# A change to a kernel

A Trainium2 kernel in Tile for eight cores. Each change is traced through the code before it is run; then its result is given, and at the end why.

## The inputs

From the reference program:

~~~python
kernel_name = 'mk_prb_d1_jaxref_r4_4ffff2'
~~~

The reference program's inputs, by name, type and shape, before any split over the cores:

~~~text
L0_attn_x: bfloat16 [16, 512, 256]
L0_attn_log_lambda: bfloat16 [64]
L0_attn_B_w: bfloat16 [64, 256]
L0_attn_C_w: bfloat16 [256, 64]
L0_attn_D_skip: bfloat16 [256]
L0_attn_ssm_norm_w: bfloat16 [256]
L0_attn_ffn_norm_w: bfloat16 [256]
L0_attn_w1: bfloat16 [688, 256]
L0_attn_w2: bfloat16 [256, 688]
L0_attn_w3: bfloat16 [688, 256]
L0_ffn_gate_w: bfloat16 [32, 256]
L0_ffn_gate_bias: bfloat16 [32]
L0_ffn_w_gate: bfloat16 [32, 128, 256]
L0_ffn_w_up: bfloat16 [32, 128, 256]
L0_ffn_w_down: bfloat16 [32, 256, 128]
L0_ffn_sh_gate: bfloat16 [256, 256]
L0_ffn_sh_up: bfloat16 [256, 256]
L0_ffn_sh_down: bfloat16 [256, 256]
~~~

## The kernel

This version passes the check below. Lines that stand in the diff are not repeated here, as marked.

~~~python
# ... lines 1 to 3 stand in the diff
BF = mybir.dt.bfloat16
F32 = mybir.dt.float32
ALU = mybir.AluOpType
ACT = mybir.ActivationFunctionType
AX = mybir.AxisListType
P = 128
D = 256
# ... lines 11 to 75 stand in the diff
        wdv = i["ffn_w_down"].rearrange("e h i -> (e h) i")
        NW = 8
        EW = NE // NW
# ... lines 79 to 320 stand in the diff
~~~

## The check

Each version is built for the chip and then run in the instruction-level simulator with its race detector on. The run must end, and the outputs must be finite and agree with the reference within bounds. A version can fail by a data race, a semaphore race, a deadlock, NaN or inf, wrong values, a read of memory that it has not written, or a refusal by the build. The simulator fills memory that was never written with NaN and refuses most reads of bytes that still belong to an earlier tile. Tile gives a tile its slot at its first write; tiles of one tag take their slots in the order in which the code first writes them, while other ready work may be reordered; a deadlock over slots is found when the kernel is built.

## Change 1, to the kernel above

~~~diff
--- before.py
+++ after.py
@@ -1,3 +1,4 @@
+import contextlib
 import concourse.bass as bass
 from concourse import mybir
 from concourse.masks import make_identity
@@ -11,65 +12,65 @@
 NE = 32
 FF = 688
 NJ = 8
-BLOCKS = [(0, 4), (4, 2), (6, 2)]
+BLOCKS = [(0, 4), (4, 3), (7, 1)]
 CORES = ("core_a", "core_b", "hbm")
+GROUP = [list(range(8))]
 def input_shard_spec():
     return {"L0_attn_x": (CORES, None, None)}
 def kernel(tc, ins, outs):
     nc = tc.nc
-    v, s, g, pe = nc.vector, nc.scalar, nc.gpsimd, nc.tensor
+    v, s, g, pe, sp = nc.vector, nc.scalar, nc.gpsimd, nc.tensor, nc.sync
     i = {k.replace("L0_", ""): a[tuple([slice(None)] * len(a.shape))] for k, a in ins.items()}
     out = outs[0][:, :, :].flatten_outer_dims()
     x = i["attn_x"].flatten_outer_dims()
-    import contextlib
     with contextlib.ExitStack() as st:
         const = st.enter_context(tc.sbuf_pool(name="const", bufs=1))
         wp = st.enter_context(tc.sbuf_pool(name="weights", bufs=1))
         act = st.enter_context(tc.sbuf_pool(name="act", bufs=1))
-        tmp = st.enter_context(tc.sbuf_pool(name="tmp", bufs=2))
+        tmp = st.enter_context(tc.sbuf_pool(name="tmp", bufs=3))
         work = st.enter_context(tc.sbuf_pool(name="work", bufs=4))
+        apool = st.enter_context(tc.sbuf_pool(name="apool", bufs=12))
+        cbp = st.enter_context(tc.sbuf_pool(name="cbp", bufs=9))
         dram = st.enter_context(tc.tile_pool(name="dram", bufs=1, space=bass.MemoryType.DRAM))
         pacc = st.enter_context(tc.psum_pool(name="pacc", bufs=1))
         pgu = st.enter_context(tc.psum_pool(name="pgu", bufs=4))
         psm = st.enter_context(tc.psum_pool(name="psm", bufs=2))
-        xT = act.tile([P, 2, 1024], BF, name="xT")
         x_sb = act.tile([P, NJ, D], BF, name="x_sb")
         xv = x.rearrange("(j p) d -> p j d", p=P)
-        s.dma_start(out=x_sb[:, 0:4, :], in_=xv[:, 0:4, :])
-        s.dma_start(out=x_sb[:, 4:8, :], in_=xv[:, 4:8, :])
-        nc.sync.dma_start_transpose(out=xT[:], in_=x)
-        gT = wp.tile([P, 2, NE], BF, name="gT")
-        nc.sync.dma_start_transpose(out=gT[:], in_=i["ffn_gate_w"])
-        BwT = wp.tile([P, 2, 64], BF, name="BwT")
-        nc.sync.dma_start_transpose(out=BwT[:], in_=i["attn_B_w"])
-        Cw = wp.tile([P, 2, 128], BF, name="Cw")
-        cv = i["attn_C_w"].rearrange("(c p) n -> p c n", p=P)
-        g.dma_start(out=Cw[:, :, 0:64], in_=cv)
-        g.dma_start(out=Cw[:, :, 64:128], in_=cv)
-        lam = const.tile([P, 1], BF, name="lam")
-        llv = i["attn_log_lambda"].rearrange("(n o) -> n o", o=1)
-        g.dma_start(out=lam[0:64, :], in_=llv)
-        g.dma_start(out=lam[64:128, :], in_=llv)
-        ssw = const.tile([P, 2], BF, name="ssw")
-        g.dma_start(out=ssw[:], in_=i["attn_ssm_norm_w"].rearrange("(c p) -> p c", p=P))
-        ffw = const.tile([P, 2], BF, name="ffw")
-        g.dma_start(out=ffw[:], in_=i["attn_ffn_norm_w"].rearrange("(c p) -> p c", p=P))
-        bias = const.tile([P, NE], BF, name="bias")
-        g.dma_start(out=bias[:], in_=i["ffn_gate_bias"].rearrange("(o e) -> o e", o=1).to_broadcast([P, NE]))
-        dsk = const.tile([P, D], BF, name="dsk")
-        g.dma_start(out=dsk[:], in_=i["attn_D_skip"].rearrange("(o e) -> o e", o=1).to_broadcast([P, D]))
-        ssb = const.tile([P, D], BF, name="ssb")
-        g.dma_start(out=ssb[:], in_=i["attn_ssm_norm_w"].rearrange("(o e) -> o e", o=1).to_broadcast([P, D]))
-        w2r = wp.tile([P, 2, 48], BF, name="w2r")
-        g.dma_start(out=w2r[:], in_=i["attn_w2"].rearrange("(c p) f -> p c f", p=P)[:, :, 640:688])
+        sp.dma_start(out=x_sb[:, 0:2, :], in_=xv[:, 0:2, :])
+        s.dma_start(out=x_sb[:, 2:4, :], in_=xv[:, 2:4, :])
         shg = wp.tile([P, 2, 256], BF, name="shg")
         shu = wp.tile([P, 2, 256], BF, name="shu")
         shd = wp.tile([P, 2, 256], BF, name="shd")
-        nc.sync.dma_start_transpose(out=shg[:], in_=i["ffn_sh_gate"])
-        nc.sync.dma_start_transpose(out=shu[:], in_=i["ffn_sh_up"])
-        nc.sync.dma_start_transpose(out=shd[:], in_=i["ffn_sh_down"])
-        w1T = wp.tile([P, 2, FF], BF, name="w1T")
-        w3T = wp.tile([P, 2, FF], BF, name="w3T")
+        gT = wp.tile([P, 2, NE], BF, name="gT")
+        xT = act.tile([P, 2, 1024], BF, name="xT")
+        BwT = wp.tile([P, 2, 64], BF, name="BwT")
+        sp.dma_start_transpose(out=shg[:], in_=i["ffn_sh_gate"])
+        sp.dma_start_transpose(out=shu[:], in_=i["ffn_sh_up"])
+        sp.dma_start_transpose(out=xT[:], in_=x)
+        sp.dma_start_transpose(out=gT[:], in_=i["ffn_gate_w"])
+        s.dma_start(out=x_sb[:, 4:8, :], in_=xv[:, 4:8, :])
+        sp.dma_start_transpose(out=shd[:], in_=i["ffn_sh_down"])
+        ident = const.tile([P, P], BF, name="ident")
+        make_identity(nc, ident[:])
+        ones = const.tile([P, 512], BF, name="ones")
+        v.memset(ones[:], 1.0)
+        mhalf = const.tile([P, 4], F32, name="mhalf")
+        v.memset(mhalf[:], -0.5)
+        warm = const.tile([P, 1], F32, name="warm")
+        s.activation(out=warm[:], in_=ones[:, 0:1], func=ACT.Silu)
+        lam = const.tile([64, 1], BF, name="lam")
+        bias = const.tile([P, NE], BF, name="bias")
+        g.dma_start(out=bias[:], in_=i["ffn_gate_bias"].rearrange("(o e) -> o e", o=1).to_broadcast([P, NE]))
+        ssw = const.tile([P, 2], BF, name="ssw")
+        ffw = const.tile([P, 2], BF, name="ffw")
+        dsk = const.tile([P, D], BF, name="dsk")
+        ssb = const.tile([P, D], BF, name="ssb")
+        Cw = wp.tile([P, 2, 64], BF, name="Cw")
+        w2r = wp.tile([P, 2, 48], BF, name="w2r")
+        FP = 6 * P
+        w1T = wp.tile([P, 2, FP], BF, name="w1T")
+        w3T = wp.tile([P, 2, FP], BF, name="w3T")
         w2T = wp.tile([P, 6, D], BF, name="w2T")
         wgv = i["ffn_w_gate"].rearrange("e i h -> (e i) h")
         wuv = i["ffn_w_up"].rearrange("e i h -> (e i) h")
@@ -79,242 +80,338 @@
         wg, wu, wd = [], [], []
         for k in range(NW):
             a = wp.tile([P, 2, EW * P], BF, name=f"wg{k}")
-            nc.sync.dma_start_transpose(out=a[:], in_=wgv[k * EW * P:(k + 1) * EW * P, :])
+            sp.dma_start_transpose(out=a[:], in_=wgv[k * EW * P:(k + 1) * EW * P, :])
             b = wp.tile([P, 2, EW * P], BF, name=f"wu{k}")
-            nc.sync.dma_start_transpose(out=b[:], in_=wuv[k * EW * P:(k + 1) * EW * P, :])
+            sp.dma_start_transpose(out=b[:], in_=wuv[k * EW * P:(k + 1) * EW * P, :])
             c = wp.tile([P, 1, EW * D], BF, name=f"wd{k}")
-            nc.sync.dma_start_transpose(out=c[:], in_=wdv[k * EW * D:(k + 1) * EW * D, :])
+            sp.dma_start_transpose(out=c[:], in_=wdv[k * EW * D:(k + 1) * EW * D, :])
             wg.append(a)
             wu.append(b)
             wd.append(c)
             if k == 0:
-                nc.sync.dma_start_transpose(out=w1T[:], in_=i["attn_w1"])
-                nc.sync.dma_start_transpose(out=w3T[:], in_=i["attn_w3"])
-                nc.sync.dma_start_transpose(out=w2T[:, 0:5, :], in_=i["attn_w2"][:, 0:640])
-        ident = const.tile([P, P], BF, name="ident")
-        make_identity(nc, ident[:])
-        ones = const.tile([P, P], BF, name="ones")
-        v.memset(ones[:], 1.0)
-        mhalf = const.tile([P, NJ], F32, name="mhalf")
-        v.memset(mhalf[:], -0.5)
-        def rsqrt(o, a, eps):
-            t = tmp.tile([P, NJ], F32, name="rs")
-            v.tensor_scalar_add(t[:], a, eps)
-            g.tensor_tensor(out=o, in0=t[:], in1=mhalf[:], op=ALU.pow)
+                sp.dma_start_transpose(out=BwT[:], in_=i["attn_B_w"])
+        sp.dma_start_transpose(out=w1T[:, :, 0:FF], in_=i["attn_w1"])
+        sp.dma_start_transpose(out=w3T[:, :, 0:FF], in_=i["attn_w3"])
+        sp.dma_start_transpose(out=w2T[:, 0:5, :], in_=i["attn_w2"][:, 0:640])
+        wps = psm.tile([P, 512], F32, name="wps", tag="sm")
+        for k in range(8):
+            pe.matmul(wps[:], lhsT=ones[:, 0:P], rhs=ones[:], start=True, stop=True)
         mv = const.tile([P, NJ, 2], F32, name="mv")
-        for j in range(NJ):
-            bs = tmp.tile([P, 6], F32, name="bs")
-            v.bn_stats(out=bs[:], in_=x_sb[:, j, :])
-            v.bn_aggr(out=mv[:, j, :], in_=bs[:])
-        mean = mv[:, :, 0]
-        var = mv[:, :, 1]
         rstd = const.tile([P, NJ], F32, name="rstd")
-        rsqrt(rstd[:], var, 1e-5)
+        ve = const.tile([P, NJ], F32, name="ve")
+        xn = act.tile([P, NJ, D], BF, name="xn")
+        xnT = act.tile([P, 2, 1024], BF, name="xnT")
+        def ln(j0, n):
+            for j in range(j0, j0 + n):
+                bs = tmp.tile([P, 6], F32, name="bs")
+                v.bn_stats(out=bs[:], in_=x_sb[:, j, :])
+                v.bn_aggr(out=mv[:, j, :], in_=bs[:])
+            js = slice(j0, j0 + n)
+            v.tensor_scalar_add(ve[:, js], mv[:, js, 1], 1e-5)
+            g.tensor_tensor(out=rstd[:, js], in0=ve[:, js], in1=mhalf[:, 0:n], op=ALU.pow)
+            for j in range(j0, j0 + n):
+                v.tensor_scalar(out=xn[:, j, :], in0=x_sb[:, j, :], scalar1=mv[:, j, 0:1], scalar2=rstd[:, j:j + 1],
+                                op0=ALU.subtract, op1=ALU.mult)
+        def transposed(dst, src, j0, n, scale=None):
+            pt = psm.tile([P, 2, n, P], BF, name="pt", tag="sm")
+            for k in range(n):
+                for c in range(2):
+                    pe.transpose(pt[:, c, k, :], src[:, j0 + k, c * P:(c + 1) * P], ident[:])
+            for c in range(2):
+                d = dst[:, c, j0 * P:(j0 + n) * P]
+                sv = pt[:, c, :, :].rearrange("p a b -> p (a b)")
+                if scale is not None:
+                    s.activation(out=d, in_=sv, func=ACT.Copy, scale=scale[:, c:c + 1])
+                elif c == 0 or j0 >= 4:
+                    s.copy(out=d, in_=sv)
+                else:
+                    v.tensor_copy(d, sv)
+        ln(0, 2)
+        ln(2, 2)
+        transposed(xnT, xn, 0, 2)
+        transposed(xnT, xn, 2, 2)
+        wsum = const.tile([P, NE], F32, name="wsum")
+        bias5 = const.tile([P, NE], F32, name="bias5")
+        v.tensor_scalar_add(bias5[:], bias[:], 0.5)
+        cd = [dram.tile([NE, 512], BF, name=f"cd{h}") for h in range(2)]
+        BIG = 1e30
+        sh3 = [P, 4, NE]
+        def b3(a, n):
+            return a.unsqueeze(2).to_broadcast([P, 4, n])
+        def e3(a):
+            return a.unsqueeze(1).to_broadcast(sh3)
+        def route_steps(h):
+            js = slice(4 * h, 4 * h + 4)
+            R = {}
+            def t(name, shape, dt=F32):
+                R[name] = act.tile(shape, dt, name=f"{name}{h}", tag=f"r_{name}")
+                return R[name]
+            def s1():
+                if h == 0:
+                    ws = psm.tile([P, NE], F32, name="ws", tag="sm")
+                    for c in range(2):
+                        pe.matmul(ws[:], lhsT=ones[:, 0:P], rhs=gT[:, c, :], start=(c == 0), stop=(c == 1))
+                    v.tensor_copy(wsum[:], ws[:])
+                lg = psm.tile(sh3, F32, name="lg", tag="sm")
+                for k in range(4):
+                    j = 4 * h + k
+                    for c in range(2):
+                        pe.matmul(lg[:, k, :], lhsT=xT[:, c, j * P:(j + 1) * P], rhs=gT[:, c, :], start=(c == 0), stop=(c == 1))
+                mw = t("mw", sh3)
+                g.tensor_tensor(out=mw[:], in0=e3(wsum[:]), in1=b3(mv[:, js, 0], NE), op=ALU.mult)
+                v.tensor_tensor(out=mw[:], in0=lg[:], in1=mw[:], op=ALU.subtract)
+                v.tensor_tensor(out=mw[:], in0=mw[:], in1=b3(rstd[:, js], NE), op=ALU.mult)
+                th = t("th", sh3)
+                s.activation(out=th[:], in_=mw[:], func=ACT.Tanh, scale=0.5)
+                scores = t("scores", sh3)
+                g.tensor_scalar(out=scores[:], in0=th[:], scalar1=0.5, scalar2=0.5, op0=ALU.mult, op1=ALU.add)
+                sc = t("sc", sh3)
+                v.scalar_tensor_tensor(out=sc[:], in0=th[:], scalar=0.5, in1=e3(bias5[:]), op0=ALU.mult, op1=ALU.add)
+            def s2():
+                scp = R["sc"][:].rearrange("p j (g a b) -> p (j g) a b", a=2, b=2)
+                hi = t("hi", [P, 32, 2])
+                pr = t("pr", [P, 32, 2])
+                v.tensor_tensor(out=hi[:], in0=scp[:, :, :, 0], in1=scp[:, :, :, 1], op=ALU.max)
+                v.tensor_tensor(out=pr[:], in0=scp[:, :, :, 0], in1=scp[:, :, :, 1], op=ALU.add)
+                gs = t("gs", [P, 32])
+                g2 = t("g2", [P, 32])
+                v.tensor_tensor(out=gs[:], in0=hi[:, :, 0], in1=hi[:, :, 1], op=ALU.add)
+                v.tensor_tensor(out=g2[:], in0=pr[:, :, 0], in1=pr[:, :, 1], op=ALU.max)
+                v.tensor_tensor(out=gs[:], in0=gs[:], in1=g2[:], op=ALU.max)
+                gm = t("gm", [P, 32])
+                gtop = t("gtop", [P, 4, 8])
+                for k in range(4):
+                    v.max(out=gtop[:, k, :], in_=gs[:, k * 8:(k + 1) * 8])
+                v.memset(gtop[:, :, 4:8], -BIG)
+                for k in range(4):
+                    v.match_replace(out=gm[:, k * 8:(k + 1) * 8], in_to_replace=gtop[:, k, :], in_values=gs[:, k * 8:(k + 1) * 8],
+                                    imm_value=BIG)
+            def s3():
+                msk = t("msk", sh3)
+                v.scalar_tensor_tensor(out=msk[:].rearrange("p j (g a) -> p (j g) a", a=4),
+                                       in0=R["gm"][:].unsqueeze(2).to_broadcast([P, 32, 4]), scalar=BIG,
+                                       in1=R["sc"][:].rearrange("p j (g a) -> p (j g) a", a=4), op0=ALU.is_equal, op1=ALU.mult)
+                top = t("top", [P, 4, 8])
+                mr = t("mr", sh3)
+                for k in range(4):
+                    v.max(out=top[:, k, :], in_=msk[:, k, :])
+                for k in range(4):
+                    v.match_replace(out=mr[:, k, :], in_to_replace=top[:, k, :], in_values=msk[:, k, :], imm_value=BIG)
+            def s4():
+                cw = t("cw", sh3)
+                v.scalar_tensor_tensor(out=cw[:], in0=R["mr"][:], scalar=BIG, in1=R["scores"][:], op0=ALU.is_equal, op1=ALU.mult)
+                den = t("den", [P, 4])
+                v.reduce_sum(out=den[:], in_=cw[:], axis=AX.X)
+                v.tensor_scalar_add(den[:], den[:], 1e-20)
+                v.reciprocal(den[:], den[:])
+                comb = t("comb", sh3, BF)
+                v.scalar_tensor_tensor(out=comb[:], in0=cw[:], scalar=2.5, in1=b3(den[:], NE), op0=ALU.mult, op1=ALU.mult)
+                cps = psm.tile([NE, 512], BF, name="cps", tag="sm")
+                for k in range(4):
+                    pe.transpose(cps[:, k * P:(k + 1) * P], comb[:, k, :], ident[:])
+                cT = t("cT", [NE, 512], BF)
+                s.copy(out=cT[:], in_=cps[:])
+                sp.dma_start(out=cd[h][:], in_=cT[:])
+            return [s1, s2, s3, s4]
+        def load_cb(b, e4, eng):
+            j0, nj = BLOCKS[b]
+            T = nj * P
+            t = cbp.tile([P, 2048], BF, name="cb", tag="cb")
+            tv = t[:, 0:4 * T].rearrange("p (e t) -> p e t", e=4)
+            h, jj = divmod(j0, 4)
+            src = cd[h][e4 * 4:(e4 + 1) * 4, jj * P:jj * P + T]
+            ins_ = eng.dma_start(out=tv, in_=src.unsqueeze(0).to_broadcast([P, 4, T]))
+            return tv, ins_
+        CwT = wp.tile([64, D], BF, name="CwT")
+        dsw = const.tile([P, D], BF, name="dsw")
+        lamf = const.tile([64, 1], F32, name="lamf")
+        ffwf = const.tile([P, 2], F32, name="ffwf")
         v2 = const.tile([P, NJ], F32, name="v2")
-        v.tensor_mul(v2[:], rstd[:], rstd[:])
-        v.tensor_mul(v2[:], v2[:], var)
         r2 = const.tile([P, NJ], F32, name="r2")
-        rsqrt(r2[:], v2[:], 1e-6)
-        xn = act.tile([P, NJ, D], BF, name="xn")
-        for j in range(NJ):
-            v.tensor_scalar(out=xn[:, j, :], in0=x_sb[:, j, :], scalar1=mv[:, j, 0:1], scalar2=rstd[:, j:j + 1],
-                            op0=ALU.subtract, op1=ALU.mult)
-        def transpose_in(dst, src, scale=None):
-            for j2 in range(2):
+        ms = const.tile([P, NJ], F32, name="ms")
+        r3 = const.tile([P, NJ], F32, name="r3")
+        x2 = act.tile([P, NJ, D], F32, name="x2")
+        xd = act.tile([P, 4, D], F32, name="xd")
+        z = act.tile([P, NJ, D], BF, name="z")
+        zT = act.tile([P, 2, 1024], BF, name="zT")
+        hsT = {}
+        def small_loads():
+            g.dma_start(out=lam[:], in_=i["attn_log_lambda"].rearrange("(n o) -> n o", o=1))
+            g.dma_start(out=ssw[:], in_=i["attn_ssm_norm_w"].rearrange("(c p) -> p c", p=P))
+            g.dma_start(out=dsk[:], in_=i["attn_D_skip"].rearrange("(o e) -> o e", o=1).to_broadcast([P, D]))
+            g.dma_start(out=ssb[:], in_=i["attn_ssm_norm_w"].rearrange("(o e) -> o e", o=1).to_broadcast([P, D]))
+            g.dma_start(out=Cw[:], in_=i["attn_C_w"].rearrange("(c p) n -> p c n", p=P))
+            g.dma_start(out=ffw[:], in_=i["attn_ffn_norm_w"].rearrange("(c p) -> p c", p=P))
+            g.dma_start(out=w2r[:], in_=i["attn_w2"].rearrange("(c p) f -> p c f", p=P)[:, :, 640:688])
+        def ssm_setup():
+            s.activation(out=lamf[:], in_=lam[:], func=ACT.Tanh, scale=0.5)
+            v.tensor_scalar(out=lamf[:], in0=lamf[:], scalar1=0.5, scalar2=0.5, op0=ALU.mult, op1=ALU.add)
+            for c in range(2):
+                v.tensor_scalar_mul(BwT[:, c, :], BwT[:, c, :], ssw[:, c:c + 1])
+            g.tensor_tensor(out=dsw[:], in0=dsk[:], in1=ssb[:], op=ALU.mult)
+            v.tensor_copy(ffwf[:], ffw[:])
+            ctp = psm.tile([64, D], BF, name="ctp", tag="sm")
+            for c in range(2):
+                pe.transpose(ctp[:, c * P:(c + 1) * P], Cw[:, c, :], ident[:])
+            s.copy(out=CwT[:], in_=ctp[:])
+        def w2_tail():
+            g.memset(w1T[:, :, FF:FP], 0.0)
+            g.memset(w3T[:, :, FF:FP], 0.0)
+            g.memset(w2T[:, 5, :], 0.0)
+            w2p = psm.tile([48, D], BF, name="w2p", tag="sm")
+            for c in range(2):
+                pe.transpose(w2p[:, c * P:(c + 1) * P], w2r[:, c, :], ident[:])
+            s.copy(out=w2T[0:48, 5, :], in_=w2p[:])
+        def r2_step(h):
+            js = slice(4 * h, 4 * h + 4)
+            g.tensor_tensor(out=v2[:, js], in0=rstd[:, js], in1=rstd[:, js], op=ALU.mult)
+            g.tensor_tensor(out=v2[:, js], in0=v2[:, js], in1=mv[:, js, 1], op=ALU.mult)
+            g.tensor_scalar(out=v2[:, js], in0=v2[:, js], scalar1=1e-6, scalar2=None, op0=ALU.add)
+            g.tensor_tensor(out=r2[:, js], in0=v2[:, js], in1=mhalf[:], op=ALU.pow)
+        def xd_step(h):
+            for k in range(4):
+                j = 4 * h + k
+                g.tensor_tensor(out=xd[:, j % 4, :], in0=xn[:, j, :], in1=dsw[:], op=ALU.mult)
+                g.tensor_scalar(out=xd[:, j % 4, :], in0=xd[:, j % 4, :], scalar1=r2[:, j:j + 1], scalar2=None, op0=ALU.mult)
+                g.tensor_tensor(out=xd[:, j % 4, :], in0=xd[:, j % 4, :], in1=xn[:, j, :], op=ALU.add)
+        def scan_step(h):
+            js = slice(4 * h, 4 * h + 4)
+            bu = psm.tile([P, 4, 64], F32, name="bu", tag="sm")
+            for k in range(4):
+                j = 4 * h + k
                 for c in range(2):
-                    pt = psm.tile([P, 4, P], BF, name="pt", tag="sm")
-                    for k in range(4):
-                        pe.transpose(pt[:, k, :], src[:, j2 * 4 + k, c * P:(c + 1) * P], ident[:])
-                    d = dst[:, c, j2 * 512:(j2 + 1) * 512]
-                    sv = pt[:].rearrange("p a b -> p (a b)")
-                    if scale is None:
-                        s.copy(out=d, in_=sv)
-                    else:
-                        s.activation(out=d, in_=sv, func=ACT.Copy, scale=scale[:, c:c + 1])
-        xnT = act.tile([P, 2, 1024], BF, name="xnT")
-        transpose_in(xnT, xn)
-        lamf = const.tile([P, 1], F32, name="lamf")
-        lg = psm.tile([P, NJ, NE], F32, name="lg", tag="sm")
-        for j in range(NJ):
-            for c in range(2):
-                pe.matmul(lg[:, j, :], lhsT=xT[:, c, j * P:(j + 1) * P], rhs=gT[:, c, :], start=(c == 0), stop=(c == 1))
-        ws = psm.tile([P, NE], F32, name="ws", tag="sm")
-        for c in range(2):
-            pe.matmul(ws[:], lhsT=ones[:], rhs=gT[:, c, :], start=(c == 0), stop=(c == 1))
-        wsum = const.tile([P, NE], F32, name="wsum")
-        v.tensor_copy(wsum[:], ws[:])
-        def b3(a, n):
-            return a.unsqueeze(2).to_broadcast([P, NJ, n])
-        def e3(a):
-            return a.unsqueeze(1).to_broadcast([P, NJ, NE])
-        sh3 = [P, NJ, NE]
-        mw = act.tile(sh3, F32, name="mw")
-        v.tensor_tensor(out=mw[:], in0=e3(wsum[:]), in1=b3(mean, NE), op=ALU.mult)
-        v.tensor_tensor(out=mw[:], in0=lg[:], in1=mw[:], op=ALU.subtract)
-        v.tensor_tensor(out=mw[:], in0=mw[:], in1=b3(rstd[:], NE), op=ALU.mult)
-        scores = act.tile(sh3, F32, name="scores")
-        s.activation(out=scores[:], in_=mw[:], func=ACT.Sigmoid)
-        s.activation(out=lamf[:], in_=lam[:], func=ACT.Sigmoid)
-        sc = act.tile(sh3, F32, name="sc")
-        v.tensor_tensor(out=sc[:], in0=scores[:], in1=e3(bias[:]), op=ALU.add)
-        scp = sc[:].rearrange("p j (g a b) -> p (j g) a b", a=2, b=2)
-        hi = act.tile([P, 64, 2], F32, name="hi")
-        lo = act.tile([P, 64, 2], F32, name="lo")
-        v.tensor_tensor(out=hi[:], in0=scp[:, :, :, 0], in1=scp[:, :, :, 1], op=ALU.max)
-        v.tensor_tensor(out=lo[:], in0=scp[:, :, :, 0], in1=scp[:, :, :, 1], op=ALU.min)
-        gs = act.tile([P, 64], F32, name="gs")
-        g2 = act.tile([P, 64], F32, name="g2")
-        g3 = act.tile([P, 64], F32, name="g3")
-        v.tensor_tensor(out=gs[:], in0=hi[:, :, 0], in1=hi[:, :, 1], op=ALU.max)
-        v.tensor_tensor(out=g2[:], in0=hi[:, :, 0], in1=hi[:, :, 1], op=ALU.min)
-        v.tensor_tensor(out=g3[:], in0=lo[:, :, 0], in1=lo[:, :, 1], op=ALU.max)
-        v.tensor_tensor(out=g2[:], in0=g2[:], in1=g3[:], op=ALU.max)
-        v.tensor_tensor(out=gs[:], in0=gs[:], in1=g2[:], op=ALU.add)
-        BIG = 1e30
-        gm = act.tile([P, NJ, 8], F32, name="gm")
-        gtop = act.tile([P, NJ, 8], F32, name="gtop")
-        for j in range(NJ):
-            v.max(out=gtop[:, j, :], in_=gs[:, j * 8:(j + 1) * 8])
-        v.memset(gtop[:, :, 4:8], -BIG)
-        for j in range(NJ):
-            v.match_replace(out=gm[:, j, :], in_to_replace=gtop[:, j, :], in_values=gs[:, j * 8:(j + 1) * 8], imm_value=BIG)
-        gsel = act.tile([P, 64], F32, name="gsel")
-        v.tensor_scalar(out=gsel[:], in0=gm[:].rearrange("p j g -> p (j g)"), scalar1=BIG, scalar2=None, op0=ALU.is_equal)
-        msk = act.tile(sh3, F32, name="msk")
-        v.tensor_tensor(out=msk[:].rearrange("p j (g a) -> p (j g) a", a=4), in0=sc[:].rearrange("p j (g a) -> p (j g) a", a=4),
-                        in1=gsel[:].unsqueeze(2).to_broadcast([P, 64, 4]), op=ALU.mult)
-        top = act.tile([P, NJ, 8], F32, name="top")
-        mr = act.tile(sh3, F32, name="mr")
-        for j in range(NJ):
-            v.max(out=top[:, j, :], in_=msk[:, j, :])
-        for j in range(NJ):
-            v.match_replace(out=mr[:, j, :], in_to_replace=top[:, j, :], in_values=msk[:, j, :], imm_value=BIG)
-        cw = act.tile(sh3, F32, name="cw")
-        v.scalar_tensor_tensor(out=cw[:], in0=mr[:], scalar=BIG, in1=scores[:], op0=ALU.is_equal, op1=ALU.mult)
-        den = const.tile([P, NJ], F32, name="den")
-        v.reduce_sum(out=den[:], in_=cw[:], axis=AX.X)
-        v.tensor_scalar_add(den[:], den[:], 1e-20)
-        v.reciprocal(den[:], den[:])
-        comb = act.tile(sh3, BF, name="comb")
-        v.scalar_tensor_tensor(out=comb[:], in0=cw[:], scalar=2.5, in1=b3(den[:], NE), op0=ALU.mult, op1=ALU.mult)
-        cps = psm.tile([NE, 1024], BF, name="cps", tag="sm")
-        for j in range(NJ):
-            pe.transpose(cps[:, j * P:(j + 1) * P], comb[:, j, :], ident[:])
-        cT = act.tile([NE, 1024], BF, name="cT")
-        v.tensor_copy(cT[:], cps[:])
-        cd = dram.tile([NE, 1024], BF, name="cd")
-        g.dma_start(out=cd[:], in_=cT[:])
-        cbp = st.enter_context(tc.sbuf_pool(name="cbp", bufs=9))
-        def load_cb(b, e4):
-            j0, nj = BLOCKS[b]
-            t = cbp.tile([P, 4, 512], BF, name="cb", tag="cb")
-            src = cd[e4 * 4:(e4 + 1) * 4, j0 * P:(j0 + nj) * P]
-            g.dma_start(out=t[:, :, 0:nj * P], in_=src.unsqueeze(0).to_broadcast([P, 4, nj * P]))
-            return t
-        for c in range(2):
-            v.tensor_scalar_mul(BwT[:, c, :], BwT[:, c, :], ssw[:, c:c + 1])
-        CwT = wp.tile([P, D], BF, name="CwT")
-        ctp = psm.tile([P, D], BF, name="ctp", tag="sm")
-        for c in range(2):
-            pe.transpose(ctp[:, c * P:(c + 1) * P], Cw[:, c, :], ident[:])
-        v.tensor_copy(CwT[:], ctp[:])
-        w2p = psm.tile([48, D], BF, name="w2p", tag="sm")
-        for c in range(2):
-            pe.transpose(w2p[:, c * P:(c + 1) * P], w2r[:, c, :], ident[:])
-        v.tensor_copy(w2T[0:48, 5, :], w2p[:])
-        dsw = const.tile([P, D], BF, name="dsw")
-        v.tensor_mul(dsw[:], dsk[:], ssb[:])
-        bu = psm.tile([P, NJ, 64], F32, name="bu", tag="sm")
-        for j in range(NJ):
-            for c in range(2):
-                pe.matmul(bu[:, j, :], lhsT=xnT[:, c, j * P:(j + 1) * P], rhs=BwT[:, c, :], start=(c == 0), stop=(c == 1))
-        bus = act.tile([P, 4, 2, 64], BF, name="bus")
-        v.tensor_tensor(out=bus[:].rearrange("p j s n -> p s j n"), in0=bu[:].rearrange("p (s j) n -> p s j n", s=2),
-                        in1=r2[:].rearrange("p (s j) -> p s j", s=2).unsqueeze(3).to_broadcast([P, 2, 4, 64]), op=ALU.mult)
-        bt = psm.tile([P, 512], BF, name="bt", tag="sm")
-        for j in range(4):
-            pe.transpose(bt[:, j * P:(j + 1) * P], bus[:, j, :, :].rearrange("p s n -> p (s n)"), ident[:])
-        hsT = act.tile([P, 512], BF, name="hsT")
-        v.tensor_tensor_scan(out=hsT[:], data0=lamf[:].to_broadcast([P, 512]), data1=bt[:], initial=0.0, op0=ALU.mult, op1=ALU.add)
-        x2 = act.tile([P, NJ, D], F32, name="x2")
-        for j in range(NJ):
-            t = tmp.tile([P, D], F32, name="xd")
-            v.tensor_tensor(out=t[:], in0=xn[:, j, :], in1=dsw[:], op=ALU.mult)
-            v.scalar_tensor_tensor(out=x2[:, j, :], in0=t[:], scalar=r2[:, j:j + 1], in1=xn[:, j, :], op0=ALU.mult, op1=ALU.add)
-        ss = const.tile([P, NJ, 2], F32, name="ss")
-        for j in range(NJ):
-            q, jj = divmod(j, 4)
+                    pe.matmul(bu[:, k, :], lhsT=xnT[:, c, j * P:(j + 1) * P], rhs=BwT[:, c, :], start=(c == 0), stop=(c == 1))
+            bus = act.tile([P, 4, 64], BF, name=f"bus{h}")
+            v.tensor_tensor(out=bus[:], in0=bu[:], in1=r2[:, js].unsqueeze(2).to_broadcast([P, 4, 64]), op=ALU.mult)
+            bt = psm.tile([64, 512], BF, name="bt", tag="sm")
+            for k in range(4):
+                pe.transpose(bt[:, k * P:(k + 1) * P], bus[:, k, :], ident[:])
+            hsT[h] = act.tile([64, 512], BF, name=f"hsT{h}")
+            v.tensor_tensor_scan(out=hsT[h][:], data0=lamf[:].to_broadcast([64, 512]), data1=bt[:], initial=0.0,
+                                 op0=ALU.mult, op1=ALU.add)
+        def x2_step(j):
+            h, k = divmod(j, 4)
             yp = psm.tile([P, D], F32, name="yp", tag="sm")
-            pe.matmul(yp[:], lhsT=hsT[q * 64:(q + 1) * 64, jj * P:(jj + 1) * P], rhs=CwT[q * 64:(q + 1) * 64, :], start=True, stop=True)
-            v.tensor_tensor(out=x2[:, j, :], in0=x2[:, j, :], in1=yp[:], op=ALU.add)
-            bs = tmp.tile([P, 6], F32, name="bs2")
-            v.bn_stats(out=bs[:], in_=x2[:, j, :])
-            v.bn_aggr(out=ss[:, j, :], in_=bs[:])
-        ms = const.tile([P, NJ], F32, name="ms")
-        v.tensor_mul(ms[:], ss[:, :, 0], ss[:, :, 0])
-        v.tensor_tensor(out=ms[:], in0=ms[:], in1=ss[:, :, 1], op=ALU.add)
-        r3 = const.tile([P, NJ], F32, name="r3")
-        rsqrt(r3[:], ms[:], 1e-6)
-        z = act.tile([P, NJ, D], BF, name="z")
-        for j in range(NJ):
-            v.tensor_scalar_mul(z[:, j, :], x2[:, j, :], r3[:, j:j + 1])
-        ffwf = const.tile([P, 2], F32, name="ffwf")
-        v.tensor_copy(ffwf[:], ffw[:])
-        zT = act.tile([P, 2, 1024], BF, name="zT")
-        transpose_in(zT, z, ffwf)
-        base = x2
-        for j in range(NJ):
-            g.tensor_tensor(out=base[:, j, :], in0=x2[:, j, :], in1=x_sb[:, j, :], op=ALU.add)
+            pe.matmul(yp[:], lhsT=hsT[h][:, k * P:(k + 1) * P], rhs=CwT[:], start=True, stop=True)
+            v.tensor_tensor(out=x2[:, j, :], in0=xd[:, j % 4, :], in1=yp[:], op=ALU.add)
+            sq = tmp.tile([P, D], F32, name="sq")
+            s.activation(out=sq[:], in_=x2[:, j, :], func=ACT.Square, accum_out=ms[:, j:j + 1])
+        def z_step(h):
+            js = slice(4 * h, 4 * h + 4)
+            g.tensor_scalar(out=ms[:, js], in0=ms[:, js], scalar1=1.0 / D, scalar2=1e-6, op0=ALU.mult, op1=ALU.add)
+            g.tensor_tensor(out=r3[:, js], in0=ms[:, js], in1=mhalf[:], op=ALU.pow)
+            for k in range(4):
+                j = 4 * h + k
+                s.activation(out=z[:, j, :], in_=x2[:, j, :], func=ACT.Copy, scale=r3[:, j:j + 1])
+        def base_step(h):
+            for k in range(4):
+                j = 4 * h + k
+                g.tensor_tensor(out=x2[:, j, :], in0=x2[:, j, :], in1=x_sb[:, j, :], op=ALU.add)
         units = []
         for k in range(2):
             units.append(dict(wg=lambda c, k=k: shg[:, c, k * P:(k + 1) * P], wu=lambda c, k=k: shu[:, c, k * P:(k + 1) * P],
-                              wd=shd[:, k, :], src=xnT, rows=P, c=None))
-        moe = []
+                              wd=shd[:, k, :], src=xnT, c=None))
         for e in range(NE):
             q, r = divmod(e, EW)
-            moe.append(dict(wg=lambda c, q=q, r=r: wg[q][:, c, r * P:(r + 1) * P], wu=lambda c, q=q, r=r: wu[q][:, c, r * P:(r + 1) * P],
-                            wd=wd[q][:, 0, r * D:(r + 1) * D], src=xnT, rows=P, c=e))
-        ffn = []
+            units.append(dict(wg=lambda c, q=q, r=r: wg[q][:, c, r * P:(r + 1) * P], wu=lambda c, q=q, r=r: wu[q][:, c, r * P:(r + 1) * P],
+                              wd=wd[q][:, 0, r * D:(r + 1) * D], src=xnT, c=e))
         for f in range(6):
-            n = min(P, FF - f * P)
-            ffn.append(dict(wg=lambda c, f=f, n=n: w1T[:, c, f * P:f * P + n], wu=lambda c, f=f, n=n: w3T[:, c, f * P:f * P + n],
-                            wd=w2T[0:n, f, :], src=zT, rows=n, c=None))
-        units = units + ffn + moe
-        nbk = len(BLOCKS)
+            units.append(dict(wg=lambda c, f=f: w1T[:, c, f * P:(f + 1) * P], wu=lambda c, f=f: w3T[:, c, f * P:(f + 1) * P],
+                              wd=w2T[:, f, :], src=zT, c=None))
+        order = {1: units[0:2] + units[2:34] + units[34:40],
+                 4: units[2:34] + units[0:2] + units[34:36] + units[36:40]}
+        r0 = route_steps(0)
+        r1 = route_steps(1)
+        cbs = {}
+        last_pool = []
+        def cb_load(b, es, eng):
+            for e4 in es:
+                cbs[b, e4], ii = load_cb(b, e4, eng)
+                last_pool.append(ii)
+        bg = {
+            (0, 0): [r0[0]],
+            (0, 1): [r0[1]],
+            (0, 2): [r0[2], r0[3], lambda: cb_load(0, [0], s), lambda: cb_load(0, range(1, 8), g), small_loads],
+            (0, 9): [lambda: ln(4, 2)],
+            (0, 10): [lambda: ln(6, 2)],
+            (0, 11): [ssm_setup, lambda: r2_step(0)],
+            (0, 12): [lambda: xd_step(0)],
+            (0, 13): [lambda: transposed(xnT, xn, 4, 4)],
+            (0, 14): [lambda: scan_step(0)],
+            (0, 16): [lambda: x2_step(0)],
+            (0, 17): [lambda: x2_step(1)],
+            (0, 18): [lambda: x2_step(2)],
+            (0, 19): [lambda: x2_step(3)],
+            (0, 21): [lambda: z_step(0), w2_tail],
+            (0, 23): [lambda: transposed(zT, z, 0, 4, ffwf), lambda: base_step(0)],
+            (0, 25): [r1[0]],
+            (0, 27): [r1[1]],
+            (0, 29): [r1[2]],
+            (0, 31): [r1[3], lambda: cb_load(1, range(0, 8), g)],
+            (0, 33): [lambda: r2_step(1), lambda: xd_step(1)],
+            (1, 2): [lambda: scan_step(1)],
+            (1, 4): [lambda: x2_step(4)],
+            (1, 5): [lambda: x2_step(5)],
+            (1, 6): [lambda: x2_step(6)],
+            (1, 7): [lambda: x2_step(7)],
+            (1, 9): [lambda: z_step(1)],
+            (1, 11): [lambda: transposed(zT, z, 4, 4, ffwf), lambda: base_step(1)],
+            (1, 20): [lambda: cb_load(2, range(0, 8), g)],
+        }
         every = [act.tile([P, 8, n, D], BF, name=f"every{b}") for b, (j0, n) in enumerate(BLOCKS)]
         mine = [act.tile([P, n, D], BF, name=f"mine{b}") for b, (j0, n) in enumerate(BLOCKS)]
-        with tc.collective(replica_groups=[list(range(8))], shared_outs=[t[:] for t in every], sems=nbk) as cc:
-            for b, (j0, nj) in enumerate(BLOCKS):
-                T = nj * P
-                t0 = j0 * P
-                nb = (nj + 1) // 2
-                acc = [pacc.tile([P, 2, D], F32, name=f"acc{b}_{k}", tag=f"acc{(j0 // 2 + k) % 2}") for k in range(nb)]
-                cb = [load_cb(b, e4) for e4 in range(8)]
-                for ui, u in enumerate(units):
-                    n = u["rows"]
-                    gp = pgu.tile([P, 512], F32, name="gp", tag="gu")
-                    up = pgu.tile([P, 512], F32, name="up", tag="gu")
-                    for c in range(2):
-                        pe.matmul(gp[0:n, 0:T], lhsT=u["wg"](c), rhs=u["src"][:, c, t0:t0 + T], start=(c == 0), stop=(c == 1))
-                    for c in range(2):
-                        pe.matmul(up[0:n, 0:T], lhsT=u["wu"](c), rhs=u["src"][:, c, t0:t0 + T], start=(c == 0), stop=(c == 1))
-                    sg = work.tile([P, 512], BF, name="sg")
-                    s.activation(out=sg[0:n, 0:T], in_=gp[0:n, 0:T], func=ACT.Silu)
-                    a = work.tile([P, 512], BF, name="a")
-                    v.tensor_tensor(out=a[0:n, 0:T], in0=sg[0:n, 0:T], in1=up[0:n, 0:T], op=ALU.mult)
-                    if u["c"] is not None:
-                        e = u["c"]
-                        a2 = work.tile([P, 512], BF, name="a2")
-                        v.tensor_tensor(out=a2[:, 0:T], in0=a[:, 0:T], in1=cb[e // 4][:, e % 4, 0:T], op=ALU.mult)
-                        a = a2
+        def block(b):
+            j0, nj = BLOCKS[b]
+            T = nj * P
+            t0 = j0 * P
+            G = 512 // T
+            if b == 2:
+                acc = [psm.tile([P, 2, D], F32, name="acc2", tag="sm")]
+            else:
+                acc = [pacc.tile([P, 2, D], F32, name=f"acc{b}_{k}", tag=f"acc{k}") for k in range(2)]
+            us = order[G]
+            nb = len(us) // G
+            for ub in range(nb):
+                grp = us[ub * G:(ub + 1) * G]
+                for f in bg.get((b, ub), []):
+                    f()
+                gp = pgu.tile([P, G, T], F32, name="gp", tag="gu")
+                up = pgu.tile([P, G, T], F32, name="up", tag="gu")
+                for dst, key in ((gp, "wg"), (up, "wu")):
+                    for k, u in enumerate(grp):
+                        for c in range(2):
+                            pe.matmul(dst[:, k, :], lhsT=u[key](c), rhs=u["src"][:, c, t0:t0 + T], start=(c == 0), stop=(c == 1))
+                sg = work.tile([P, G, T], BF, name="sg", tag="sg")
+                s.activation(out=sg[:], in_=gp[:], func=ACT.Silu)
+                a = apool.tile([P, G, T], BF, name="a", tag="a")
+                v.tensor_tensor(out=a[:], in0=sg[:], in1=up[:], op=ALU.mult)
+                if grp[0]["c"] is not None:
+                    e = grp[0]["c"]
+                    a2 = work.tile([P, G, T], BF, name="a2", tag="a2")
+                    v.tensor_tensor(out=a2[:], in0=a[:], in1=cbs[b, e // 4][:, e % 4:e % 4 + G, :], op=ALU.mult)
+                    a = a2
+                for k, u in enumerate(grp):
+                    ui = ub * G + k
                     for jj in range(nj):
-                        pe.matmul(acc[jj // 2][:, jj % 2, :], lhsT=a[0:n, jj * P:(jj + 1) * P], rhs=u["wd"],
-                                  start=(ui == 0 and jj % 2 == 0), stop=(ui == len(units) - 1), skip_group_check=True)
-                for jj in range(nj):
-                    v.tensor_tensor(out=mine[b][:, jj, :], in0=acc[jj // 2][:, jj % 2, :], in1=base[:, j0 + jj, :], op=ALU.add)
+                        pe.matmul(acc[jj // 2][:, jj % 2, :], lhsT=a[:, k, jj * P:(jj + 1) * P], rhs=u["wd"],
+                                  start=(ui == 0 and jj % 2 == 0), stop=(ui == len(us) - 1), skip_group_check=True)
+            for jj in range(nj):
+                v.tensor_tensor(out=mine[b][:, jj, :], in0=acc[jj // 2][:, jj % 2, :], in1=x2[:, j0 + jj, :], op=ALU.add)
+        ov = out.rearrange("(r j p) d -> p r j d", r=8, p=P)
+        def store(cc, b, engs):
+            j0, nj = BLOCKS[b]
+            cc.wait_inc(cc.sems[b], 16, acquire=[every[b][:]])
+            n = 8 // len(engs)
+            for k, eng in enumerate(engs):
+                for r in range(k * n, (k + 1) * n):
+                    eng.dma_start(out=ov[:, r, j0:j0 + nj, :], in_=every[b][:, r, :, :])
+        block(0)
+        tc.hold_ready_signals(GROUP, last_pool[-1].ins)
+        with tc.collective(replica_groups=GROUP, shared_outs=[t[:] for t in every], sems=len(BLOCKS)) as cc:
+            for b in range(len(BLOCKS)):
+                if b:
+                    block(b)
                 cc.remote_dma_broadcast_einops(every[b][:], mine[b][:], remote_sem=cc.sems[b], repeat="R p j f -> S p R j f")
-            for b, (j0, nj) in enumerate(BLOCKS):
-                cc.wait_inc(cc.sems[b], 16, acquire=[every[b][:]])
-                ov = out.rearrange("(r j p) d -> r p j d", r=8, p=P)
-                for r in range(8):
-                    nc.sync.dma_start(out=ov[r, :, j0:j0 + nj, :], in_=every[b][:, r, :, :])
+            store(cc, 0, [sp])
+            store(cc, 1, [sp])
+            store(cc, 2, [sp, s])
~~~

### Trace

1. The hunks, in order.
- Head: `BLOCKS = [(0, 4), (4, 3), (7, 1)]`, `GROUP`, an alias `sp`; `tmp` goes to 3 bufs, `apool` (12) is new, and `cbp` (9) moves up.
- Loads: x_sb is split over two queues; transposes are reordered on `sp`; small loads move into `small_loads`; `lam`, `Cw` shrink to 64 wide; `w1T`, `w3T` are padded to 768 columns.
- Warm-up: `wps` in tag "sm", 8 matmuls.
- Layer norm, `transposed`, routing, scan and FFN norm become steps per half, placed by `bg`; `r_*` tags in `act`, `cd0`/`cd1` in DRAM.
- Units: the row count is dropped, `order` is added, G units share one `[P, G, T]` tile; `acc2` goes into "sm".
- Collective: block 0 runs before it, with `tc.hold_ready_signals`; stores may use two queues.

2. Block arithmetic. T = 512, 384, 128, so `G = 512 // T` gives 1, 1, 4; both keys are in `order`. Both lists hold 40 units, so nb is 40, 40, 10. With G=4, groups 0 to 7 are experts 4ub..4ub+3, so `e % 4` is 0 and `cbs[b, e // 4][:, 0:4, :]` matches `[P,4,128]`. Group 8 is two shared units and FFN 0 and 1, all with `c=None`, each with its own `u["src"]`. Group 9 is FFN 2 to 5. The last `bg` keys, (0,33) and (1,20), are below 40, so every step runs.

3. Space in SBUF, bytes per partition, padded to 32.
- const: 3616.
- weights: 3072 shared, 832 for gT/BwT/Cw/w2r, 9216 for w1T/w3T/w2T, 49152 experts, 512 CwT = 62784.
- act: 16384 for x_sb/xT/xn/xnT, 6048 `r_*`, 8192 x2, 4096 xd, 8192 z/zT, 1024 bus, 2048 hsT, 32768 every, 4096 mine = 82848.
- tmp: 3 × 1056 = 3168; work: 8192; apool: 12288; cbp: 9 × 4096 = 36864.
The total is 209760. The Trainium skill's SBUF page leaves about 208 KiB, 212992, after the descriptor scratch. It fits with 3232 to spare.

4. PSUM. `pacc` has tags acc0 and acc1 (2 banks), `pgu` 4, `psm` 2: eight banks. The largest "sm" tiles, `wps`, `acc2` and `pt` with n=4 (2·4·128·2 = 2048 bytes), fill one bank. It fits exactly.

5. Can "sm" deadlock? The order is wps, pt, pt, ws, lg, cps, ctp, and so on. `wps` has no reader and is released after its matmuls. Every other tile is drained by V or S with operands produced earlier in the code. `acc2` is written first in block 2, after the last "sm" tile (`pt` at (1,11)), and no `bg` key has block 2. No cycle.

6. Accumulation bits. The PSUM page says a start matmul clears the whole bank's bits on the 32-partition quadrants it writes. In `lg`, `bu` and `gp` with G=4, each group is closed by c==1 before the next starts in that bank, so finished data stays. In `acc`, only jj even at ui==0 starts; jj=1 finds cleared bits and overwrites. In block 1, jj=2 starts acc[1]; in block 2, only jj=0 exists, with start at ui 0 and stop at ui 39. Correct.

7. With no scale and j0 < 4, `transposed` reads one `pt` with `s.copy(out=d, in_=sv)` for c=0 and `v.tensor_copy(d, sv)` for c=1. Do two engines collide on the bank? The skill makes read against read a collision, but Tile's bank tracking serializes any same-bank pair of two engines within one tensor. Closed.

8. The cb slots. Block 0 takes 8 of 9. At (0,31) the current unit is index 31, e=29, so tiles e4 = 0..6 have all their readers earlier; one free plus seven released gives eight. At (1,20), e=18: cb(0,7) and cb(1,0..3) and the spare arithmetic give 1 + 4 = 5 slots at once; three loads wait on cb(1,4), (1,5), (1,6). Their readers are V multiplies in block 1. Do those need later Pool work? After (1,20) block 1 issues nothing on `g`, and `base_step(1)` was at (1,11). The wait ends.

9. The cd path. `load_cb`: b=1 gives divmod(4,4) = (1,0), columns 0:384; b=2 gives (1,3), columns 384:512. Both come from `cd1`, written in `r1[3]` at (0,31) before the loads. For block 0, `r0[3]` precedes the loads at ub 2, and ub 2 is expert 0. A scalar-queue load waits on the cd0 store, whose `s.copy(out=cT...)` stands before it. No loop.

10. Are small operands written before use? `ssw`, `lam`, `dsk`, `ssb`, `Cw`, `ffw` load at (0,2) and are read from (0,11); `bias` loads at the top, before `bias5`. `BwT` is transposed in the k==0 branch. `w2_tail` at (0,21) zeroes w1T/w3T columns 688:768 and all of `w2T[:, 5, :]`, then copies rows 0:48. FFN 5 comes at ub 39. Padded rows give silu(0)·0 = 0 against zero rows. `lamf` and `CwT` come from `ssm_setup`. Closed.

11. The DMA transpose into `w1T[:, :, 0:FF]` has a chunk stride of 768 elements, 1536 bytes, a multiple of 32; 688 is 43·16. This meets the skill's DMA transpose limits. The builder's handling of a gap between chunks is not printed.

12. x2 and xd reuse. `xd[:, j % 4, :]` is rewritten at (0,33), after x2_step(0..3) at 16 to 19. `z_step(0)` reads x2 at 21, `base_step(0)` adds x_sb at 23, and block 0's end reads the result. Half 1: x2 at (1,4..7), z at 9, zT and base at 11; FFN units at 34. Block 2 reads x2[7] and zT 896:1024, both done. Tile orders these.

13. Values. A group's best two of four is max(hi0+hi1, pr0, pr1), which `gs` forms. Sigmoid as 0.5·tanh(x/2)+0.5 is exact algebra; `sc` equals th/2 + bias + 0.5. The scan starts at 0.0 for each half, as the two 64-row halves did. `Square` with `accum_out` writes each ms column; divided by D it equals mean² + var. Does `accum_out` need a seed? ms is not cleared; the engine's accumulator is read out to it, so a plain write is the natural reading, though the clearing is not printed.

14. Engine legality. The `g` instructions touch only SBUF tiles (`wsum`, `mv`, `th`, `xn`, `x2`, `x_sb`); `lg`, `bu`, `yp` and `bt` are read by V. No V instruction has two PSUM tensors. Two SBUF inputs always start at partition 0.

15. Collective. There are three sems, each waited on for 16, as many as before per block: eight senders, unchanged call. At the call, `last_pool[-1]` is the cb(1,7) load, which depends only on local work, so holding ready signals behind it closes no cycle across cores. That load also depends on late block 0 work, after the transposes needed by it. Stores use `acquire=[every[b][:]]`, so the scalar queue's four stores of block 2 depend on the same wait. `hold_ready_signals` itself is not printed.

16. Weighing: no step found a failure. The riskiest new access is the late cb(2,·) load into slots still held by block 1; the bufs=9 count in step 8, with no Pool work needed by the readers, closes it. The remaining doubt lies in the SBUF margin of 3232 bytes, the strided transpose target and the ready-signal hold. The forecast is that it passes.

Verdict before the run: it passes the check (chance of passing: 77 in 100).

### Result

The version passed the check.

## Why change 1 passed

A near version was refused by the build:

~~~text
ValueError: Not enough space for pool "cbp" with 40 kb per partition, max_allocated=0 in MemoryType.SB. There was 29.09375 kb per partition left
Pool allocated at kernel.py:40
~~~

From that version to this one:

~~~diff
--- before.py
+++ after.py
@@ -31,5 +31,5 @@
         work = st.enter_context(tc.sbuf_pool(name="work", bufs=4))
         apool = st.enter_context(tc.sbuf_pool(name="apool", bufs=12))
-        cbp = st.enter_context(tc.sbuf_pool(name="cbp", bufs=10))
+        cbp = st.enter_context(tc.sbuf_pool(name="cbp", bufs=9))
         dram = st.enter_context(tc.tile_pool(name="dram", bufs=1, space=bass.MemoryType.DRAM))
         pacc = st.enter_context(tc.psum_pool(name="pacc", bufs=1))
@@ -145,5 +145,5 @@
             R = {}
             def t(name, shape, dt=F32):
-                R[name] = act.tile(shape, dt, name=f"{name}{h}")
+                R[name] = act.tile(shape, dt, name=f"{name}{h}", tag=f"r_{name}")
                 return R[name]
             def s1():
@@ -232,5 +232,5 @@
         r3 = const.tile([P, NJ], F32, name="r3")
         x2 = act.tile([P, NJ, D], F32, name="x2")
-        xd = act.tile([P, NJ, D], F32, name="xd")
+        xd = act.tile([P, 4, D], F32, name="xd")
         z = act.tile([P, NJ, D], BF, name="z")
         zT = act.tile([P, 2, 1024], BF, name="zT")
@@ -272,7 +272,7 @@
             for k in range(4):
                 j = 4 * h + k
-                g.tensor_tensor(out=xd[:, j, :], in0=xn[:, j, :], in1=dsw[:], op=ALU.mult)
-                g.tensor_scalar(out=xd[:, j, :], in0=xd[:, j, :], scalar1=r2[:, j:j + 1], scalar2=None, op0=ALU.mult)
-                g.tensor_tensor(out=xd[:, j, :], in0=xd[:, j, :], in1=xn[:, j, :], op=ALU.add)
+                g.tensor_tensor(out=xd[:, j % 4, :], in0=xn[:, j, :], in1=dsw[:], op=ALU.mult)
+                g.tensor_scalar(out=xd[:, j % 4, :], in0=xd[:, j % 4, :], scalar1=r2[:, j:j + 1], scalar2=None, op0=ALU.mult)
+                g.tensor_tensor(out=xd[:, j % 4, :], in0=xd[:, j % 4, :], in1=xn[:, j, :], op=ALU.add)
         def scan_step(h):
             js = slice(4 * h, 4 * h + 4)
@@ -294,5 +294,5 @@
             yp = psm.tile([P, D], F32, name="yp", tag="sm")
             pe.matmul(yp[:], lhsT=hsT[h][:, k * P:(k + 1) * P], rhs=CwT[:], start=True, stop=True)
-            v.tensor_tensor(out=x2[:, j, :], in0=xd[:, j, :], in1=yp[:], op=ALU.add)
+            v.tensor_tensor(out=x2[:, j, :], in0=xd[:, j % 4, :], in1=yp[:], op=ALU.add)
             sq = tmp.tile([P, D], F32, name="sq")
             s.activation(out=sq[:], in_=x2[:, j, :], func=ACT.Square, accum_out=ms[:, j:j + 1])
~~~

The limit that refused the near version is SBUF. The sizes printed in this version sum to 172896 bytes per partition before `cbp`; nine slots of 4096 add 36864, giving 209760.

The near version's message has 29.09375 kb, or 29792 bytes, left for `cbp`, which wanted 10 × 4096 = 40960. Three differences close the gap. `tag=f"r_{name}"` lets the two halves share the routing tiles and saves 6048. `xd = act.tile([P, 4, D], ...)` saves 4096. Nine buffers lower the demand by 4096. After the first two, 29792 + 10144 = 39936 is left, which holds nine slots with 3072 to spare but not ten. Nine slots with only one of the savings would also not fit (35840 or 33888; not run).

The sharing is sound in the code. Half 1's routing begins at `(0, 25)`, after half 0's readers at `(0, 0)` to `(0, 2)`. `xd[:, j % 4, :]` is rewritten at `(0, 33)`, after its readers `x2_step(0)` to `x2_step(3)`. The deciding rule, that a pool must fit in what is left per partition, comes from the message; a shared tag sharing slots is Tile's rule.

On a chip. No chip run of this version is shown, and a pass in the simulator leaves that open.

The trace in hindsight. The forecast was right. Step 3 decided it: its 209760 recounts exactly. Its "3232 to spare" uses the skill page's 208 KiB; the message implies 3072, 160 bytes less, from something not printed. Step 12 rightly covers the `xd` reuse and step 8 the slots of `cbp`. No step follows the reuse of the `r_` tags, although step 3 counts on it; the code order closes it.

Step 14 is false in "touch only SBUF tiles": `g.dma_start` also reads DRAM, `cd` among it. The compute instructions on `g` do stay in SBUF.

The pass settles the build's acceptance of the strided transpose target, and the simulator's view of `accum_out` and the ready-signal hold. Steps 11, 13 and 15 rested there on unprinted behaviour.

To carry over. When a change adds buffers or splits work into halves, sum every pool's padded bytes against the space left. For each tile that then shares a slot, check that the first half's last reader comes before the second half's first write.
